# PSUM bank reassignment for the attention phase (three max banks, one accumulator bank, one shared small bank) and interleaving of the stacking transposes with the projection matmuls

A Trainium2 kernel in raw Bass, reviewed for correctness before it was run.

## The reference

~~~python
import numpy as np
import jax
import jax.numpy as jnp
def _softmax(x, axis=-1):
    return jax.nn.softmax(x, axis=axis)
def _gelu(x):
    return jax.nn.gelu(x, approximate=True)
def _silu(x):
    return jax.nn.silu(x)
def _sigmoid(x):
    return jax.nn.sigmoid(x)
def _layernorm(x, axis=-1, eps=1e-05):
    m = jnp.mean(x, axis=axis, keepdims=True)
    v = jnp.var(x, axis=axis, keepdims=True)
    return (x - m) / jnp.sqrt(v + eps)
def _scatter_add(tgt, idx, src, axis=0):
    return tgt.at[idx].add(src)
def _segment_sum(src, seg, n):
    return jax.ops.segment_sum(src, seg, n)
kernel_name = 'mk_recurrent_d1_jaxref_r8_b9789c'
def setup_inputs(seed: int=0):
    np.random.seed(seed)
    _w = jnp.asarray
    def _L0_attn_setup():
        import jax, jax.numpy as jnp
        import numpy as np
        import math
        B, T, D_IN, D_OUT = (2, 256, 512, 512)
        N_HEADS, N_KV = (32, 8)
        HEAD_DIM = D_OUT // N_HEADS
        GROUP_SIZE = N_HEADS // N_KV
        ROPE_BASE = 500000.0
        CTX = 256
        def _rope_tables(head_dim, base, seq_len):
            inv_freq = 1.0 / base ** (jnp.arange(0, head_dim, 2, dtype=jnp.float32) / head_dim)
            t = jnp.arange(seq_len, dtype=jnp.float32)
            freqs = jnp.einsum('i,j->ij', t, inv_freq)
            return (jnp.cos(freqs), jnp.sin(freqs))
        def _apply_rope(x, cos, sin):
            x1, x2 = jnp.split(x, 2, axis=-1)
            c = cos[None, None]
            s = sin[None, None]
            return jnp.concatenate([x1 * c - x2 * s, x1 * s + x2 * c], axis=-1)
        key = jax.random.key(seed)
        ks = jax.random.split(key, 5)
        scale = 0.02
        return {'x': jax.random.normal(ks[0], (B, T, D_IN), dtype=jnp.float32), 'Wq': jax.random.normal(ks[1], (D_IN, D_OUT), dtype=jnp.float32) * scale, 'Wk': jax.random.normal(ks[2], (D_IN, N_KV * HEAD_DIM), dtype=jnp.float32) * scale, 'Wv': jax.random.normal(ks[3], (D_IN, N_KV * HEAD_DIM), dtype=jnp.float32) * scale, 'Wo': jax.random.normal(ks[4], (D_OUT, D_OUT), dtype=jnp.float32) * scale}
    _L0_attn_in = _L0_attn_setup()
    def _L0_ffn_setup():
        import jax, jax.numpy as jnp
        import numpy as np
        GROUP_SIZE = 128
        THRESHOLD = 0.5
        EPS = 1e-08
        def ternary_quantize_groupwise(w):
            out_f, in_f = w.shape
            num_groups = in_f // GROUP_SIZE
            g = w.reshape(out_f, num_groups, GROUP_SIZE)
            scale = jnp.maximum(jnp.mean(jnp.abs(g), axis=-1, keepdims=True), EPS)
            w_norm = g / scale
            q = jnp.where(w_norm > THRESHOLD, 1.0, jnp.where(w_norm < -THRESHOLD, -1.0, 0.0))
            return (q * scale).reshape(out_f, in_f)
        key = jax.random.key(seed)
        k1, k2 = jax.random.split(key)
        x = jax.random.normal(k1, (2, 256, 512), dtype=jnp.float32)
        weight = jax.random.normal(k2, (512, 512), dtype=jnp.float32)
        return {'x': x, 'weight': weight}
    _L0_ffn_in = _L0_ffn_setup()
    _d = {'L0_attn_x': _L0_attn_in['x'], 'L0_attn_Wq': _L0_attn_in['Wq'], 'L0_attn_Wk': _L0_attn_in['Wk'], 'L0_attn_Wv': _L0_attn_in['Wv'], 'L0_attn_Wo': _L0_attn_in['Wo'], 'L0_ffn_weight': _L0_ffn_in['weight']}
    _x0 = _d['L0_attn_x']
    _d['L0_attn_x'] = jax.random.normal(jax.random.fold_in(jax.random.key(seed), 1), (1, 1024, 512), dtype=_x0.dtype)
    del _x0
    return _d
def reference(L0_attn_x, L0_attn_Wq, L0_attn_Wk, L0_attn_Wv, L0_attn_Wo, L0_ffn_weight):
    def _L0_attn_ref(x, Wq, Wk, Wv, Wo):
        import jax, jax.numpy as jnp
        import numpy as np
        import math
        B, T, D_IN, D_OUT = (2, 256, 512, 512)
        N_HEADS, N_KV = (32, 8)
        HEAD_DIM = D_OUT // N_HEADS
        GROUP_SIZE = N_HEADS // N_KV
        ROPE_BASE = 500000.0
        CTX = 256
        def _rope_tables(head_dim, base, seq_len):
            inv_freq = 1.0 / base ** (jnp.arange(0, head_dim, 2, dtype=jnp.float32) / head_dim)
            t = jnp.arange(seq_len, dtype=jnp.float32)
            freqs = jnp.einsum('i,j->ij', t, inv_freq)
            return (jnp.cos(freqs), jnp.sin(freqs))
        def _apply_rope(x, cos, sin):
            x1, x2 = jnp.split(x, 2, axis=-1)
            c = cos[None, None]
            s = sin[None, None]
            return jnp.concatenate([x1 * c - x2 * s, x1 * s + x2 * c], axis=-1)
        b, t, _ = x.shape
        cos, sin = _rope_tables(HEAD_DIM, ROPE_BASE, t)
        q = (x @ Wq).reshape(b, t, N_HEADS, HEAD_DIM).transpose(0, 2, 1, 3)
        k = (x @ Wk).reshape(b, t, N_KV, HEAD_DIM).transpose(0, 2, 1, 3)
        v = (x @ Wv).reshape(b, t, N_KV, HEAD_DIM).transpose(0, 2, 1, 3)
        q = _apply_rope(q, cos, sin)
        k = _apply_rope(k, cos, sin)
        k_h = jnp.repeat(k, GROUP_SIZE, axis=1)
        v_h = jnp.repeat(v, GROUP_SIZE, axis=1)
        scores = jnp.einsum('bhqd,bhkd->bhqk', q, k_h) / math.sqrt(HEAD_DIM)
        causal = jnp.triu(jnp.ones((t, t), dtype=bool), k=1)
        scores = jnp.where(causal[None, None], jnp.finfo(scores.dtype).min, scores)
        attn = jax.nn.softmax(scores, axis=-1)
        ctx = jnp.einsum('bhqk,bhkd->bhqd', attn, v_h)
        ctx = ctx.transpose(0, 2, 1, 3).reshape(b, t, D_OUT)
        return ctx @ Wo
    def _L0_ffn_ref(x, weight):
        import jax, jax.numpy as jnp
        import numpy as np
        GROUP_SIZE = 128
        THRESHOLD = 0.5
        EPS = 1e-08
        def ternary_quantize_groupwise(w):
            out_f, in_f = w.shape
            num_groups = in_f // GROUP_SIZE
            g = w.reshape(out_f, num_groups, GROUP_SIZE)
            scale = jnp.maximum(jnp.mean(jnp.abs(g), axis=-1, keepdims=True), EPS)
            w_norm = g / scale
            q = jnp.where(w_norm > THRESHOLD, 1.0, jnp.where(w_norm < -THRESHOLD, -1.0, 0.0))
            return (q * scale).reshape(out_f, in_f)
        w_q = ternary_quantize_groupwise(weight)
        return jnp.einsum('bsd,od->bso', x, w_q)
    x = L0_attn_x
    xn = _layernorm(x, axis=-1)
    s = _L0_attn_ref(xn, L0_attn_Wq, L0_attn_Wk, L0_attn_Wv, L0_attn_Wo)
    g = _silu(_L0_ffn_ref(xn, L0_ffn_weight))
    x = x + s * g
    return x
_drawn_inputs = setup_inputs
def setup_inputs(seed=0):
    import zlib
    import numpy as np
    out = dict(_drawn_inputs(seed))
    spreads = {}
    factors = {}
    for name, (base, spread) in spreads.items():
        noise = np.random.default_rng([zlib.crc32(name.encode()), seed]).standard_normal(out[name].shape)
        drawn = base * np.exp(spread * noise) if base else spread * noise
        out[name] = jnp.asarray(drawn.astype(out[name].dtype))
    for name, factor in factors.items():
        out[name] = (out[name] * factor).astype(out[name].dtype)
    return out
~~~

## The kernel before

This version passed the check below.

~~~python
from contextlib import ExitStack
import numpy as np
import concourse.bass as bass
from concourse import mybir
F32 = mybir.dt.float32
BF16 = mybir.dt.bfloat16
ALU = mybir.AluOpType
ACT = mybir.ActivationFunctionType
AX = mybir.AxisListType
P = 128
D = 512
DC = D // P
T = 1024
NT = T // P
NH = 32
NG = 8
HG = NH // NG
HD = D // NH
HALF = HD // 2
QK = D + NG * HD
QKV = QK + NG * HD
QKH = NH + NG
NPROD = 6
KS = NPROD * HD
KM = KS + 3
QUANT = 128
NQ = D // QUANT
THRESHOLD = 0.5
SCALE_EPS = 1e-8
LN_EPS = 1e-5
SM_SCALE = 1.0 / float(np.sqrt(HD))
LOWEST = -3.0e38
ROPE_BASE = 500000.0
UNITS = NT * (NT + 1) // 2
SPAN = 512 // P
Q_SLOT = (0, 0, 0, 1, 1, 2)
K_SLOT = (0, 1, 2, 0, 1, 0)
TURN_BANKS = (0, 5)
PROJ_BANKS = (1, 3)
STACK_BANKS = (6, 7)
SCORE_BANKS = (0, 1, 2)
MAX_BANKS = (3, 4)
ACC_BANKS = (5, 6)
ROW_BANK = 7
MERGE_BANK = 3
OUT_BANKS = (4, 7)
PROBS = 4
def first_unit(s):
    return s * (s + 1) // 2
def max_chunks(s):
    return [(half, j) for half in range(s // SPAN + 1) for j in range(HG)]
def chunks_before(s):
    return sum(len(max_chunks(r)) for r in range(s))
CHUNKS = chunks_before(NT)
def attention_steps():
    lead = 14.0
    steps = []
    cost = {}
    for s in range(NT):
        for half, j in max_chunks(s):
            width = min(s + 1 - half * SPAN, SPAN) * P
            cost[s, half, j] = width / 0.96 + 70
    whole, at = sum(cost.values()), 0.0
    for (s, half, j), c in cost.items():
        steps.append((at / whole * UNITS - lead, "max", (s, half, j)))
        at += c
        if (half, j) == max_chunks(s)[-1]:
            steps.append((at / whole * UNITS - lead, "split", (s,)))
            steps.append((at / whole * UNITS - lead + 3.05, "row", (s,)))
    lag = 2.5
    for s in range(NT):
        for kt in range(s + 1):
            u = first_unit(s) + kt
            steps.append((u, "score", (s, kt)))
            steps.append((u + lag, "value", (s, kt)))
        steps.append((u + lag + 0.1, "drain", (s,)))
        steps.append((u + lag + 1.6, "turn", (s,)))
    first = first_unit(NT - 1)
    steps.append((first + SPAN - 1 + lag + 0.2 - UNITS, "load", (0,)))
    steps.append((UNITS - 1 + lag + 0.2 - UNITS, "load", (1,)))
    return sorted(steps, key=lambda x: x[0])
STEPS = attention_steps()
def steps_within(start, stop, spans):
    found = [(time + UNITS * dg, dg, kind, args) for dg in spans for time, kind, args in STEPS
             if start <= time + UNITS * dg < stop]
    return [x[1:] for x in sorted(found, key=lambda x: x[0])]
PROLOGUE = steps_within(-UNITS, 0, (0,))
FIRST_BODY = steps_within(0, UNITS, (0, 1))
BODY = steps_within(0, UNITS, (-1, 0, 1))
LAST_BODY = steps_within(0, UNITS, (-1, 0))
EPILOGUE = steps_within(UNITS, 2 * UNITS, (0,))
def attention(eng, steps):
    def walk(plan, g):
        for dg, kind, args in plan:
            if kind in steps:
                steps[kind](g + dg, *args)
    walk(FIRST_BODY, 0)
    with eng.Fori(1, NG - 1) as g:
        walk(BODY, g)
    walk(LAST_BODY, NG - 1)
    walk(EPILOGUE, NG - 1)
def prologue(steps, linear=None):
    for i, (_, kind, args) in enumerate(PROLOGUE):
        for n in range(1, DC):
            if linear and i == len(PROLOGUE) * (n - 1) // (DC - 1):
                linear(NT - DC + n)
        if kind in steps:
            steps[kind](0, *args)
def wait(eng, sem, value):
    if not isinstance(value, int) or value > 0:
        eng.wait_ge(sem, value)
def pass_waits(eng, sem):
    eng.sem_inc(sem, 1)
def build(nc, x, wq, wk, wv, wo, weight, rope_cos, rope_sin, out):
    with ExitStack() as ctx:
        def sb(name, shape, dt=F32):
            return ctx.enter_context(nc.sbuf_tensor(name, shape, dt))
        def sem(name):
            return ctx.enter_context(nc.semaphore(name))
        x_sb = sb("x_sb", [P, NT, D])
        xn = sb("xn", [P, 2, D])
        xnT = sb("xnT", [P, DC, T])
        w_qkv = sb("w_qkv", [P, DC, QKV])
        w_lin = sb("w_lin", [P, DC, D])
        w_linT = sb("w_linT", [P, DC, D])
        w_out = w_linT
        cos_sb = sb("cos_sb", [P, NT, HD])
        sin_sb = sb("sin_sb", [P, NT, HD])
        gate = sb("gate", [P, NT, D])
        qst = sb("qst", [KM, NG * NT * HG * P], BF16)
        kst = sb("kst", [KM, NG * T], BF16)
        v_all = sb("v_all", [P, NG * NT * HD])
        v_grp = sb("v_grp", [P, NT, 2 * HD])
        ident = sb("ident", [P, P])
        ident_b = sb("ident_b", [P, P], BF16)
        causal = sb("causal", [P, SPAN * P])
        stats = sb("stats", [P, NT, 6])
        mean_var = sb("mean_var", [P, NT, 2])
        var_eps = sb("var_eps", [P, NT])
        std = sb("std", [P, NT])
        rstd = sb("rstd", [P, NT])
        q_sum = sb("q_sum", [P, DC * NQ])
        q_scale = sb("q_scale", [P, DC * NQ])
        q_above = sb("q_above", [P, DC * NQ])
        q_below = sb("q_below", [P, DC * NQ])
        w_pos = sb("w_pos", [P, D])
        w_neg = sb("w_neg", [P, D])
        rope_a = sb("rope_a", [P, QK])
        rope_b = sb("rope_b", [P, QK])
        roped = sb("roped", [P, QK])
        rest = sb("rest", [P, QK])
        parts = sb("parts", [P, 2, QKH, NPROD, HD], BF16)
        tanh_z = sb("tanh_z", [P, 2, D])
        top = sb("top", [P, 2, 2, HG])
        top_rest = sb("top_rest", [P, 2, HG])
        top_parts = sb("top_parts", [P, 2, HG, 3], BF16)
        seen = xn
        probs = w_lin
        drained = sb("drained", [P, 2, P])
        rden = sb("rden", [P, 2, HG])
        attn = xnT[:, :, :].rearrange("p c t -> p (c t)")
        attnT = w_qkv[:, 0:2, 0:D]
        gated = w_qkv[:, 2:4, 0:D]
        bank = ctx.enter_context(nc.psum_tensor("bank", [P, 8, 512], F32))
        banks_flat = bank[:, :, :].rearrange("p b n -> p (b n)")
        x_in = [sem(f"x_in{t}") for t in range(NT)]
        wqkv_in, wout_in, wlin_in, rope_in, out_done = map(sem, ("wqkv_in", "wout_in", "wlin_in", "rope_in", "out_done"))
        zeroed, ident_ready, causal_ready, ones_ready = map(sem, ("zeroed", "ident_ready", "causal_ready", "ones_ready"))
        stats_done, mean_done, eps_done, std_done, rstd_done, xn_done = map(
            sem, ("stats_done", "mean_done", "eps_done", "std_done", "rstd_done", "xn_done"))
        quant_step, signs_done, quant_done = map(sem, ("quant_step", "signs_done", "quant_done"))
        turned, turn_copied, qkv_done = map(sem, ("turned", "turn_copied", "qkv_done"))
        rope_done, roped_done, high_done, rest_done, mid_done, low_done = map(
            sem, ("rope_done", "roped_done", "high_done", "rest_done", "mid_done", "low_done"))
        stacked, stack_out_a, stack_out_v = map(sem, ("stacked", "stack_out_a", "stack_out_v"))
        z_done, tanh_done, gate_done = map(sem, ("z_done", "tanh_done", "gate_done"))
        max_scored, max_taken, split_step, row_turned, row_placed = map(
            sem, ("max_scored", "max_taken", "split_step", "row_turned", "row_placed"))
        v_loaded, scored, exp_done, masked, valued, acc_drained, acc_turned, rden_done, divided = map(
            sem, ("v_loaded", "scored", "exp_done", "masked", "valued", "acc_drained", "acc_turned", "rden_done", "divided"))
        pool_passed, dve_passed = sem("pool_passed"), sem("dve_passed")
        merged, merge_copied, projected, gated_done, summed = map(
            sem, ("merged", "merge_copied", "projected", "gated_done", "summed"))
        def q_rows(p0, p1, g, s, j=0, n=HG):
            return qst[p0:p1, bass.ds(g * (NT * HG * P) + (s * HG + j) * P, n * P)]
        def k_rows(p1, g, kt, n=1):
            return kst[0:p1, bass.ds(g * T + kt * P, n * P)]
        def tile_no(g, s):
            return g * NT + s
        def unit_no(g, s, kt):
            return g * UNITS + first_unit(s) + kt
        def chunk_no(g, s, half, j):
            return g * CHUNKS + chunks_before(s) + half * HG + j
        def heads(ap):
            return ap.rearrange("p (h d) -> p h d", d=HD)
        def z_bank(t):
            return TURN_BANKS[t % 2]
        def stack_src(n, b):
            flat = bank[0:KS, STACK_BANKS[n % 2], :].bitcast(BF16)
            return flat.rearrange("p (g n) -> p g n", g=2 if b < NH // 8 else NG)
        def stack_dst(t, b):
            if b < NH // 8:
                return qst[0:KS, :].rearrange("p (g t n) -> p g t n", g=NG, t=NT)[:, 2 * b:2 * b + 2, t, :]
            return kst[0:KS, :].rearrange("p (g t n) -> p g t n", g=NG, t=NT)[:, :, t, :]
        block = ctx.enter_context(nc.Block())
        @block.sync
        def _(sp):
            x_rows = x.rearrange("a (t p) d -> p (a t) d", p=P)
            for t in range(2):
                sp.dma_start(x_sb[:, t, :], x_rows[:, t, :]).then_inc(x_in[t], 16)
            sp.dma_start(w_qkv[:, :, 0:D], wq.rearrange("(c p) n -> p c n", p=P)).then_inc(wqkv_in, 16)
            sp.dma_start(w_lin[:, :, :], weight.rearrange("(c p) n -> p c n", p=P)).then_inc(wlin_in, 16)
            for t in range(2, NT):
                sp.dma_start(x_sb[:, t, :], x_rows[:, t, :]).then_inc(x_in[t], 16)
            sp.wait_ge(z_done, NT)
            sp.dma_start(w_out[:, :, :], wo.rearrange("(c p) n -> p c n", p=P)).then_inc(wout_in, 16)
            out_rows = out.rearrange("a (t p) d -> p (a t) d", p=P)
            for t in range(NT):
                sp.wait_ge(summed, t + 1)
                sp.dma_start(out_rows[:, t, :], x_sb[:, t, :]).then_inc(out_done, 16)
            sp.wait_ge(out_done, 16 * NT)
        @block.gpsimd
        def _(pool):
            pool.memset(v_grp[:, :, HD:2 * HD], 1.0).then_inc(ones_ready, 1)
            for m in (ident, ident_b, causal):
                pool.memset(m[:, :], 0.0).then_inc(zeroed, 1)
            pool.wait_ge(zeroed, 3)
            for m in (ident, ident_b):
                pool.affine_select(out=m[:, :], in_=m[:, :], compare_op=ALU.not_equal, fill=1.0, base=0,
                                   pattern=[[-1, P]], channel_multiplier=1).then_inc(ident_ready, 1)
            last_tile = causal[:, (SPAN - 1) * P:SPAN * P]
            pool.affine_select(out=last_tile, in_=last_tile, compare_op=ALU.is_ge, fill=LOWEST, base=0,
                               pattern=[[-1, P]], channel_multiplier=1).then_inc(causal_ready, 1)
            pool.wait_ge(causal_ready, 1)
            pool.memset(kst[KS:KM, :], 1.0).then_inc(ones_ready, 1)
            pool.wait_ge(ones_ready, 2)
            def quantise(c):
                pool.wait_ge(signs_done, c + 1)
                pool.tensor_tensor(w_lin[:, c, :], w_pos[:, :], w_neg[:, :], ALU.subtract).then_inc(quant_done, 1)
            quantise(0)
            for t in range(NT):
                pool.wait_ge(rope_done, t + 1)
                if t >= 1:
                    pool.wait_ge(high_done, t)
                pool.tensor_tensor(roped[:, :], rope_a[:, :], rope_b[:, :], ALU.add).then_inc(roped_done, 1)
                if t + 1 < DC:
                    quantise(t + 1)
                pool.wait_ge(mid_done, t + 1)
                stk = parts[:, t % 2]
                pool.tensor_tensor(stk[:, 0:NH, 5, :], heads(rest[:, 0:D]), stk[:, 0:NH, 3, :], ALU.subtract)
                pool.tensor_tensor(stk[:, NH:QKH, 2, :], heads(rest[:, D:QK]), stk[:, NH:QKH, 1, :],
                                   ALU.subtract).then_inc(low_done, 1)
            def split(g, s):
                n = tile_no(g, s)
                pool.wait_ge(max_taken, chunk_no(g, s, *max_chunks(s)[-1]) + 1)
                wait(pool, row_turned, n - 1)
                pass_waits(pool, pool_passed)
                t0, t1 = top[:, s % 2, s // SPAN, :], top_rest[:, s % 2, :]
                part = [top_parts[:, s % 2, :, i] for i in range(3)]
                pool.tensor_scalar(part[0], t0, -1.0, None, ALU.mult).then_inc(split_step, 1)
                pool.wait_ge(split_step, n * 5 + 1)
                pool.tensor_tensor(t1, t0, part[0], ALU.add).then_inc(split_step, 1)
                pool.wait_ge(split_step, n * 5 + 2)
                pass_waits(pool, pool_passed)
                pool.tensor_scalar(part[1], t1, -1.0, None, ALU.mult).then_inc(split_step, 1)
                pool.wait_ge(split_step, n * 5 + 3)
                pool.tensor_tensor(t1, t1, part[1], ALU.add).then_inc(split_step, 1)
                pool.wait_ge(split_step, n * 5 + 4)
                pass_waits(pool, pool_passed)
                pool.tensor_scalar(part[2], t1, -1.0, None, ALU.mult).then_inc(split_step, 1)
            def load(g, half):
                before = first_unit(NT - 1) + SPAN if half == 0 else UNITS
                wait(pool, valued, (g - 1) * UNITS + before)
                n = SPAN * HD
                pool.tensor_copy(v_grp[:, half * SPAN:(half + 1) * SPAN, 0:HD],
                                 heads(v_all[:, bass.ds(g * (2 * n) + half * n, n)])).then_inc(v_loaded, 1)
            def mask(g, s, kt):
                if kt < s:
                    return
                u = unit_no(g, s, kt)
                pool.wait_ge(exp_done, u + 1)
                pass_waits(pool, pool_passed)
                p = probs[:, (first_unit(s) + kt) % PROBS, :].rearrange("p (h q) -> p h q", h=HG)
                pool.affine_select(out=p, in_=p, compare_op=ALU.is_ge, fill=0.0, base=0,
                                   pattern=[[0, HG], [1, P]], channel_multiplier=-1).then_inc(masked, 1)
            steps = {"split": split, "load": load, "score": mask}
            pool.wait_ge(rope_done, NT)
            prologue(steps)
            attention(pool, steps)
        @block.scalar
        def _(act):
            for w, lo, hi in ((wk, D, QK), (wv, QK, QKV)):
                act.dma_start(w_qkv[:, :, lo:hi], w.rearrange("(c p) n -> p c n", p=P)).then_inc(wqkv_in, 16)
            for sbuf, dram in ((cos_sb, rope_cos), (sin_sb, rope_sin)):
                act.dma_start(sbuf[:, :, :], dram).then_inc(rope_in, 16)
            def deviation(t):
                act.wait_ge(eps_done, t + 1)
                act.activation(std[:, t:t + 1], var_eps[:, t:t + 1], ACT.Sqrt).then_inc(std_done, 1)
            turn_count = 0
            def turn_out(dst):
                nonlocal turn_count
                act.wait_ge(turned, turn_count + 1)
                src = bank[:, TURN_BANKS[turn_count % 2], :].rearrange("p (c n) -> p c n", c=DC)
                act.activation(dst, src, ACT.Copy).then_inc(turn_copied, 1)
                turn_count += 1
            def x_out(t):
                turn_out(xnT[:, :, t * P:(t + 1) * P])
            def high(t):
                act.wait_ge(roped_done, t + 1)
                if t >= 2:
                    act.wait_ge(stacked, QKH // 8 * (t - 1))
                stk = parts[:, t % 2]
                q, k = heads(roped[:, 0:D]).unsqueeze(2), heads(roped[:, D:QK]).unsqueeze(2)
                act.activation(stk[:, 0:NH, 0:3, :], q.broadcast_to([P, NH, 3, HD]), ACT.Copy)
                act.activation(stk[:, NH:QKH, 0:4:3, :], k.broadcast_to([P, NG, 2, HD]), ACT.Copy)
                act.activation(stk[:, NH:QKH, 5:6, :], k, ACT.Copy).then_inc(high_done, 1)
            def stack_out(t):
                for b in range(QKH // 8):
                    n = t * (QKH // 8) + b
                    if n % 2 == 0:
                        act.wait_ge(stacked, n + 1)
                        act.activation(stack_dst(t, b), stack_src(n, b), ACT.Copy).then_inc(stack_out_a, 1)
            def z_tanh(t):
                act.wait_ge(z_done, t + 1)
                if t >= 2:
                    act.wait_ge(gate_done, t - 1)
                act.activation(tanh_z[:, t % 2, :], bank[:, z_bank(t), :], ACT.Tanh, scale=0.5).then_inc(tanh_done, 1)
            deviation(0)
            deviation(1)
            x_out(0)
            x_out(1)
            for t in range(NT):
                if t >= 2:
                    stack_out(t - 2)
                if t < NT // 2 - 1:
                    deviation(2 * t + 2)
                    deviation(2 * t + 3)
                    x_out(2 * t + 2)
                    x_out(2 * t + 3)
                high(t)
                if t < DC:
                    turn_out(w_linT[:, :, t * P:(t + 1) * P])
                else:
                    z_tanh(t - DC)
            stack_out(NT - 2)
            z_tanh(NT - DC)
            stack_out(NT - 1)
            def exponential(g, s, kt):
                u = unit_no(g, s, kt)
                k = first_unit(s) + kt
                act.wait_ge(scored, u + 1)
                wait(act, valued, u + 1 - PROBS)
                act.activation(probs[:, k % PROBS, :], bank[:, SCORE_BANKS[k % 3], :], ACT.Exp,
                               scale=SM_SCALE).then_inc(exp_done, 1)
            def place_rows(g, s):
                act.wait_ge(row_turned, tile_no(g, s) + 1)
                act.activation(q_rows(KS, KM, g, s), bank[KS:KM, ROW_BANK, 0:HG * P // 2].bitcast(BF16),
                               ACT.Copy).then_inc(row_placed, 1)
            def drain(g, s):
                n = tile_no(g, s)
                act.wait_ge(valued, unit_no(g, s, s) + 1)
                wait(act, acc_turned, n - 1)
                act.activation(drained[:, s % 2, :], bank[:, ACC_BANKS[s % 2], 0:P], ACT.Copy).then_inc(acc_drained, 1)
            steps = {"score": exponential, "row": place_rows, "drain": drain}
            prologue(steps, z_tanh)
            attention(act, steps)
            for t in range(NT):
                act.wait_ge(merged, t + 1)
                if t >= 2:
                    act.wait_ge(projected, t - 1)
                act.activation(attnT[:, t % 2, :], bank[:, MERGE_BANK, :], ACT.Copy).then_inc(merge_copied, 1)
        @block.vector
        def _(dve):
            def normalise(t):
                dve.wait_ge(x_in[t], 16)
                dve.bn_stats(stats[:, t, :], x_sb[:, t, :]).then_inc(stats_done, 1)
                dve.wait_ge(stats_done, t + 1)
                dve.bn_aggr(mean_var[:, t, :], stats[:, t, :]).then_inc(mean_done, 1)
                dve.wait_ge(mean_done, t + 1)
                dve.tensor_scalar(var_eps[:, t:t + 1], mean_var[:, t, 1:2], LN_EPS, None, ALU.add).then_inc(eps_done, 1)
                dve.wait_ge(std_done, t + 1)
                dve.reciprocal(rstd[:, t:t + 1], std[:, t:t + 1]).then_inc(rstd_done, 1)
                dve.wait_ge(rstd_done, t + 1)
                if t >= 2:
                    dve.wait_ge(turned, x_turns_before(t - 2) + 1)
                dve.tensor_scalar(xn[:, t % 2, :], x_sb[:, t, :], mean_var[:, t, 0:1], rstd[:, t:t + 1],
                                  ALU.subtract, ALU.mult).then_inc(xn_done, 1)
            def quantise(c):
                if c >= 1:
                    dve.wait_ge(quant_done, c)
                for i in range(NQ):
                    n, cols = c * NQ + i, slice(i * QUANT, (i + 1) * QUANT)
                    dve.tensor_scalar(w_pos[:, cols], w_lin[:, c, cols], q_above[:, n:n + 1], q_scale[:, n:n + 1],
                                      ALU.is_gt, ALU.mult)
                    last = dve.tensor_scalar(w_neg[:, cols], w_lin[:, c, cols], q_below[:, n:n + 1],
                                             q_scale[:, n:n + 1], ALU.is_lt, ALU.mult)
                last.then_inc(signs_done, 1)
            normalise(0)
            normalise(1)
            dve.wait_ge(wlin_in, 16)
            dve.tensor_reduce(q_sum[:, :], w_lin[:, :, :].rearrange("p c (n k) -> p (c n) k", k=QUANT), AX.X, ALU.add,
                              apply_absolute_value=True).then_inc(quant_step, 1)
            dve.wait_ge(quant_step, 1)
            dve.tensor_scalar(q_scale[:, :], q_sum[:, :], 1.0 / QUANT, SCALE_EPS, ALU.mult, ALU.max).then_inc(quant_step, 1)
            dve.wait_ge(quant_step, 2)
            dve.tensor_scalar(q_above[:, :], q_scale[:, :], THRESHOLD, None, ALU.mult).then_inc(quant_step, 1)
            dve.tensor_scalar(q_below[:, :], q_scale[:, :], -THRESHOLD, None, ALU.mult).then_inc(quant_step, 1)
            dve.wait_ge(quant_step, 4)
            quantise(0)
            def rotate(t):
                dve.wait_ge(qkv_done, t + 1)
                b = PROJ_BANKS[t % 2] * 512
                qk = heads(banks_flat[:, b:b + QK])
                a, r = heads(rope_a[:, :]), heads(rope_b[:, :])
                def over_heads(table, lo, hi):
                    return table[:, t, lo:hi].unsqueeze(1).broadcast_to([P, QKH, hi - lo])
                dve.tensor_tensor(a, qk, over_heads(cos_sb, 0, HD), ALU.mult)
                dve.tensor_tensor(r[:, :, 0:HALF], qk[:, :, HALF:HD], over_heads(sin_sb, 0, HALF), ALU.mult)
                dve.tensor_tensor(r[:, :, HALF:HD], qk[:, :, 0:HALF], over_heads(sin_sb, HALF, HD), ALU.mult)
                v = v_all[:, :].rearrange("p (g t d) -> p g t d", g=NG, t=NT)[:, :, t, 0:HD]
                dve.tensor_copy(v, heads(banks_flat[:, b + QK:b + QKV])).then_inc(rope_done, 1)
            def mid(t):
                dve.wait_ge(high_done, t + 1)
                if t >= 1:
                    dve.wait_ge(low_done, t)
                stk = parts[:, t % 2]
                dve.tensor_tensor(heads(rest[:, :]), heads(roped[:, :]), stk[:, :, 0, :], ALU.subtract).then_inc(rest_done, 1)
                dve.wait_ge(rest_done, t + 1)
                q, k = heads(rest[:, 0:D]).unsqueeze(2), heads(rest[:, D:QK]).unsqueeze(2)
                dve.tensor_copy(stk[:, 0:NH, 3:5, :], q.broadcast_to([P, NH, 2, HD]))
                dve.tensor_copy(stk[:, NH:QKH, 1:5:3, :], k.broadcast_to([P, NG, 2, HD])).then_inc(mid_done, 1)
            def stack_out(t):
                for b in range(QKH // 8):
                    n = t * (QKH // 8) + b
                    if n % 2 == 1:
                        dve.wait_ge(stacked, n + 1)
                        dve.tensor_copy(stack_dst(t, b), stack_src(n, b)).then_inc(stack_out_v, 1)
            def gating(t):
                dve.wait_ge(tanh_done, t + 1)
                dve.scalar_tensor_tensor(gate[:, t, :], tanh_z[:, t % 2, :], 1.0, bank[:, z_bank(t), :],
                                         ALU.add, ALU.mult).then_inc(gate_done, 1)
            dve.wait_ge(rope_in, 32)
            for t in range(NT):
                rotate(t)
                if t >= 2:
                    stack_out(t - 2)
                if t < NT // 2 - 1:
                    normalise(2 * t + 2)
                    normalise(2 * t + 3)
                if t + 1 < DC:
                    quantise(t + 1)
                mid(t)
                if t >= DC:
                    gating(t - DC)
            stack_out(NT - 2)
            gating(NT - DC)
            stack_out(NT - 1)
            def maximum(g, s, half, j):
                n, c = tile_no(g, s), chunk_no(g, s, half, j)
                dve.wait_ge(max_scored, c + 1)
                if (half, j) == (0, 0):
                    wait(dve, split_step, (n - 1) * 5)
                b = MAX_BANKS[(chunks_before(s) + half * HG + j) % 2]
                tiles = s + 1 - half * SPAN
                to = top[:, s % 2, half, j:j + 1]
                if tiles > SPAN:
                    dve.tensor_reduce(to, bank[:, b, :], AX.X, ALU.max).then_inc(max_taken, 1)
                    return
                start = LOWEST
                if half:
                    dve.wait_ge(max_taken, chunk_no(g, s, 0, j) + 1)
                    start = top[:, s % 2, 0, j:j + 1]
                pass_waits(dve, dve_passed)
                w = tiles * P
                dve.tensor_tensor_reduce(seen[:, b % 2, 0:w], bank[:, b, 0:w], causal[:, SPAN * P - w:], 1.0, start,
                                         ALU.add, ALU.max, to).then_inc(max_taken, 1)
            def divide(g, s):
                n = tile_no(g, s)
                dve.wait_ge(acc_turned, n + 1)
                res = bank[:, ACC_BANKS[s % 2], P:2 * P].rearrange("p (h d) -> p h d", h=HG)
                r = rden[:, s % 2, :]
                dve.reciprocal(r, res[:, :, HD]).then_inc(rden_done, 1)
                dve.wait_ge(rden_done, n + 1)
                to = attn[:, bass.ds(g * (HG * HD) + s * D, HG * HD)]
                dve.tensor_tensor(heads(to), res[:, :, 0:HD], r.unsqueeze(2).broadcast_to([P, HG, HD]),
                                  ALU.mult).then_inc(divided, 1)
            dve.wait_ge(causal_ready, 1)
            steps = {"max": maximum, "turn": divide}
            prologue(steps, gating)
            attention(dve, steps)
            for t in range(NT):
                dve.wait_ge(projected, t + 1)
                dve.scalar_tensor_tensor(gated[:, t % 2, :], bank[:, OUT_BANKS[t % 2], :], 0.5, gate[:, t, :],
                                         ALU.mult, ALU.mult).then_inc(gated_done, 1)
                dve.wait_ge(gated_done, t + 1)
                dve.tensor_tensor(x_sb[:, t, :], gated[:, t % 2, :], x_sb[:, t, :], ALU.add).then_inc(summed, 1)
        @block.tensor
        def _(pe):
            turn_count = 0
            def turn(src):
                nonlocal turn_count
                wait(pe, turn_copied, turn_count - 1)
                for c in range(DC):
                    last = pe.transpose(bank[:, TURN_BANKS[turn_count % 2], c * P:(c + 1) * P],
                                        src[:, c * P:(c + 1) * P], ident[:, :])
                last.then_inc(turned, 1)
                turn_count += 1
            def x_turn(t):
                pe.wait_ge(xn_done, t + 1)
                turn(xn[:, t % 2, :])
            def project(t):
                pe.wait_ge(turn_copied, x_turns_before(t) + 1)
                if t >= 2:
                    pe.wait_ge(rope_done, t - 1)
                b = PROJ_BANKS[t % 2]
                for lo, hi, dst in ((0, D, b), (D, QKV, b + 1)):
                    for c in range(DC):
                        last = pe.matmul(bank[:, dst, 0:hi - lo], xnT[:, c, t * P:(t + 1) * P], w_qkv[:, c, lo:hi],
                                         start=(c == 0), stop=(c == DC - 1))
                last.then_inc(qkv_done, 1)
            def linear(t):
                if t == 0:
                    pe.wait_ge(turn_copied, turn_count)
                if t >= 2:
                    pe.wait_ge(gate_done, t - 1)
                for c in range(DC):
                    last = pe.matmul(bank[:, z_bank(t), :], xnT[:, c, t * P:(t + 1) * P], w_linT[:, c, :],
                                     start=(c == 0), stop=(c == DC - 1))
                last.then_inc(z_done, 1)
            def stack(t):
                pe.wait_ge(low_done, t + 1)
                pe.wait_ge(mid_done, t + 1)
                pe.wait_ge(high_done, t + 1)
                for b in range(QKH // 8):
                    n = t * (QKH // 8) + b
                    wait(pe, stack_out_v if n % 2 else stack_out_a, n // 2)
                    dst = bank[0:KS, STACK_BANKS[n % 2], :].bitcast(BF16)
                    for i in range(8):
                        last = pe.transpose(dst[:, i * P:(i + 1) * P],
                                            parts[:, t % 2, 8 * b + i].rearrange("p n d -> p (n d)"), ident_b[:, :])
                    last.then_inc(stacked, 1)
            pe.wait_ge(ident_ready, 2)
            x_turn(0)
            x_turn(1)
            pe.wait_ge(wqkv_in, 48)
            for t in range(NT):
                project(t)
                if t >= 2:
                    stack(t - 2)
                if t < NT // 2 - 1:
                    x_turn(2 * t + 2)
                    x_turn(2 * t + 3)
                if t < DC:
                    pe.wait_ge(quant_done, t + 1)
                    turn(w_lin[:, t, :])
                else:
                    linear(t - DC)
            stack(NT - 2)
            linear(NT - DC)
            stack(NT - 1)
            def score_for_max(g, s, half, j):
                c = chunks_before(s) + half * HG + j
                wait(pe, max_taken, chunk_no(g, s, half, j) - 1)
                n = min(s + 1 - half * SPAN, SPAN)
                pe.matmul(bank[:, MAX_BANKS[c % 2], 0:n * P], q_rows(0, KS, g, s, j, 1), k_rows(KS, g, half * SPAN, n),
                          start=True, stop=True).then_inc(max_scored, 1)
            def turn_rows(g, s):
                n = tile_no(g, s)
                pe.wait_ge(split_step, (n + 1) * 5)
                wait(pe, row_placed, n)
                dst = bank[KS:KM, ROW_BANK, 0:HG * P // 2].bitcast(BF16)
                for j in range(HG):
                    last = pe.transpose(dst[:, j * P:(j + 1) * P], top_parts[:, s % 2, j, :], ident_b[:, :])
                last.then_inc(row_turned, 1)
            def score(g, s, kt):
                u, k = unit_no(g, s, kt), first_unit(s) + kt
                if kt == 0:
                    pe.wait_ge(row_placed, tile_no(g, s) + 1)
                wait(pe, exp_done, u - 2)
                pe.matmul(bank[:, SCORE_BANKS[k % 3], :], k_rows(KM, g, kt), q_rows(0, KM, g, s),
                          start=True, stop=True).then_inc(scored, 1)
            def value(g, s, kt):
                u, k = unit_no(g, s, kt), first_unit(s) + kt
                if kt == 0:
                    wait(pe, divided, tile_no(g, s) - 1)
                if (s, kt) in ((0, 0), (SPAN, SPAN)):
                    pe.wait_ge(v_loaded, 2 * g + 1 + (s > 0))
                pe.wait_ge(exp_done, u + 1)
                if kt == s:
                    pe.wait_ge(masked, tile_no(g, s) + 1)
                for j in range(HG):
                    last = pe.matmul(bank[j * 2 * HD:(j + 1) * 2 * HD, ACC_BANKS[s % 2], 0:P], v_grp[:, kt, :],
                                     probs[:, k % PROBS, j * P:(j + 1) * P], start=(kt == 0), stop=(kt == s))
                last.then_inc(valued, 1)
            def turn_back(g, s):
                pe.wait_ge(acc_drained, tile_no(g, s) + 1)
                pe.transpose(bank[:, ACC_BANKS[s % 2], P:2 * P], drained[:, s % 2, :], ident[:, :]).then_inc(acc_turned, 1)
            steps = {"max": score_for_max, "row": turn_rows, "score": score, "value": value, "turn": turn_back}
            pe.wait_ge(stack_out_a, NT * (QKH // 8) // 2)
            pe.wait_ge(stack_out_v, NT * (QKH // 8) // 2)
            pe.wait_ge(ones_ready, 2)
            prologue(steps, linear)
            pe.wait_ge(gate_done, NT)
            attention(pe, steps)
            pe.wait_ge(wout_in, 16)
            def merge(t):
                pe.wait_ge(divided, tile_no(NG - 1, t) + 1)
                wait(pe, merge_copied, t)
                for c in range(DC):
                    last = pe.transpose(bank[:, MERGE_BANK, c * P:(c + 1) * P],
                                        attn[:, t * D + c * P:t * D + (c + 1) * P], ident[:, :])
                last.then_inc(merged, 1)
            merge(0)
            for t in range(NT):
                if t + 1 < NT:
                    merge(t + 1)
                pe.wait_ge(merge_copied, t + 1)
                wait(pe, gated_done, t - 1)
                for c in range(DC):
                    last = pe.matmul(bank[:, OUT_BANKS[t % 2], :], attnT[:, t % 2, c * P:(c + 1) * P], w_out[:, c, :],
                                     start=(c == 0), stop=(c == DC - 1))
                last.then_inc(projected, 1)
def x_turns_before(t):
    return t + max(0, t // 2 - 1)
def rope_tables():
    inv = (1.0 / ROPE_BASE ** (np.arange(0, HD, 2, dtype=np.float32) / np.float32(HD))).astype(np.float32)
    freqs = np.arange(T, dtype=np.float32)[:, None] * inv[None, :]
    cos, sin = np.cos(freqs).astype(np.float32), np.sin(freqs).astype(np.float32)
    def by_tile(a):
        return np.ascontiguousarray(a.reshape(NT, P, HD).transpose(1, 0, 2))
    return by_tile(np.concatenate([cos, cos], 1)), by_tile(np.concatenate([-sin, sin], 1))
_INS = ["L0_attn_x", "L0_attn_Wq", "L0_attn_Wk", "L0_attn_Wv", "L0_attn_Wo", "L0_ffn_weight"]
def kernel(**inputs):
    import concourse.bacc as bacc
    from concourse.bass_utils import run_bass_kernel_spmd
    nc = bacc.Bacc("TRN2", target_bir_lowering=False, num_devices=1)
    arrays = {name: np.ascontiguousarray(inputs[name]) for name in _INS}
    arrays["rope_cos"], arrays["rope_sin"] = rope_tables()
    args = [nc.dram_tensor(name, a.shape, mybir.dt.from_np(a.dtype), kind="ExternalInput").ap()
            for name, a in arrays.items()]
    out = nc.dram_tensor("out", (1, T, D), F32, kind="ExternalOutput").ap()
    build(nc, *args, out)
    got = run_bass_kernel_spmd(nc, [arrays], core_ids=[0])
    return got.results[0]["out"]
~~~

## The change

The change gives the row-maximum stage a third PSUM bank, so the tensor engine can run further ahead of the vector engine. To free that bank, the value accumulator shrinks to one bank, and the row transposes share another bank with the transposed results. Waits derived from the static step schedule guard the shared bank. Before attention, the bf16 stacking transposes are spread between the projection and linear matmuls, and one more linear tile moves ahead of the attention prologue.

~~~diff
--- before.py
+++ after.py
@@ -38,11 +38,11 @@
 TURN_BANKS = (0, 5)
 PROJ_BANKS = (1, 3)
 STACK_BANKS = (6, 7)
 SCORE_BANKS = (0, 1, 2)
-MAX_BANKS = (3, 4)
-ACC_BANKS = (5, 6)
-ROW_BANK = 7
+MAX_BANKS = (3, 4, 7)
+ACC_BANK = 5
+SMALL_BANK = 6
 MERGE_BANK = 3
 OUT_BANKS = (4, 7)
 PROBS = 4
 def first_unit(s):
@@ -88,8 +88,12 @@
 FIRST_BODY = steps_within(0, UNITS, (0, 1))
 BODY = steps_within(0, UNITS, (-1, 0, 1))
 LAST_BODY = steps_within(0, UNITS, (-1, 0))
 EPILOGUE = steps_within(UNITS, 2 * UNITS, (0,))
+def issued_before(kind, at):
+    return sum(time + UNITS * dg < at for dg in (-1, 0, 1) for time, k, _ in STEPS if k == kind) - NT
+def time_of(kind, s):
+    return next(time for time, k, args in STEPS if k == kind and args == (s,))
 def attention(eng, steps):
     def walk(plan, g):
         for dg, kind, args in plan:
             if kind in steps:
@@ -100,11 +104,10 @@
     walk(LAST_BODY, NG - 1)
     walk(EPILOGUE, NG - 1)
 def prologue(steps, linear=None):
     for i, (_, kind, args) in enumerate(PROLOGUE):
-        for n in range(1, DC):
-            if linear and i == len(PROLOGUE) * (n - 1) // (DC - 1):
-                linear(NT - DC + n)
+        if linear and i in (0, len(PROLOGUE) // 2):
+            linear(NT - 2 + (i > 0))
         if kind in steps:
             steps[kind](0, *args)
 def wait(eng, sem, value):
     if not isinstance(value, int) or value > 0:
@@ -153,9 +156,9 @@
         tanh_z = sb("tanh_z", [P, 2, D])
         top = sb("top", [P, 2, 2, HG])
         top_rest = sb("top_rest", [P, 2, HG])
         top_parts = sb("top_parts", [P, 2, HG, 3], BF16)
-        seen = xn
+        seen = w_qkv[:, 0:3, 0:D]
         probs = w_lin
         drained = sb("drained", [P, 2, P])
         rden = sb("rden", [P, 2, HG])
         attn = xnT[:, :, :].rearrange("p c t -> p (c t)")
@@ -344,8 +347,9 @@
                     z_tanh(t - DC)
             stack_out(NT - 2)
             z_tanh(NT - DC)
             stack_out(NT - 1)
+            z_tanh(NT - DC + 1)
             def exponential(g, s, kt):
                 u = unit_no(g, s, kt)
                 k = first_unit(s) + kt
                 act.wait_ge(scored, u + 1)
@@ -353,15 +357,15 @@
                 act.activation(probs[:, k % PROBS, :], bank[:, SCORE_BANKS[k % 3], :], ACT.Exp,
                                scale=SM_SCALE).then_inc(exp_done, 1)
             def place_rows(g, s):
                 act.wait_ge(row_turned, tile_no(g, s) + 1)
-                act.activation(q_rows(KS, KM, g, s), bank[KS:KM, ROW_BANK, 0:HG * P // 2].bitcast(BF16),
+                act.activation(q_rows(KS, KM, g, s), bank[KS:KM, SMALL_BANK, 0:HG * P // 2].bitcast(BF16),
                                ACT.Copy).then_inc(row_placed, 1)
             def drain(g, s):
                 n = tile_no(g, s)
                 act.wait_ge(valued, unit_no(g, s, s) + 1)
                 wait(act, acc_turned, n - 1)
-                act.activation(drained[:, s % 2, :], bank[:, ACC_BANKS[s % 2], 0:P], ACT.Copy).then_inc(acc_drained, 1)
+                act.activation(drained[:, s % 2, :], bank[:, ACC_BANK, 0:P], ACT.Copy).then_inc(acc_drained, 1)
             steps = {"score": exponential, "row": place_rows, "drain": drain}
             prologue(steps, z_tanh)
             attention(act, steps)
             for t in range(NT):
@@ -440,11 +444,11 @@
                 dve.scalar_tensor_tensor(gate[:, t, :], tanh_z[:, t % 2, :], 1.0, bank[:, z_bank(t), :],
                                          ALU.add, ALU.mult).then_inc(gate_done, 1)
             dve.wait_ge(rope_in, 32)
             for t in range(NT):
+                if t >= 2:
+                    stack_out(t - 2)
                 rotate(t)
-                if t >= 2:
-                    stack_out(t - 2)
                 if t < NT // 2 - 1:
                     normalise(2 * t + 2)
                     normalise(2 * t + 3)
                 if t + 1 < DC:
@@ -454,14 +458,16 @@
                     gating(t - DC)
             stack_out(NT - 2)
             gating(NT - DC)
             stack_out(NT - 1)
+            gating(NT - DC + 1)
             def maximum(g, s, half, j):
                 n, c = tile_no(g, s), chunk_no(g, s, half, j)
                 dve.wait_ge(max_scored, c + 1)
                 if (half, j) == (0, 0):
                     wait(dve, split_step, (n - 1) * 5)
-                b = MAX_BANKS[(chunks_before(s) + half * HG + j) % 2]
+                i = (chunks_before(s) + half * HG + j) % 3
+                b = MAX_BANKS[i]
                 tiles = s + 1 - half * SPAN
                 to = top[:, s % 2, half, j:j + 1]
                 if tiles > SPAN:
                     dve.tensor_reduce(to, bank[:, b, :], AX.X, ALU.max).then_inc(max_taken, 1)
@@ -471,14 +477,14 @@
                     dve.wait_ge(max_taken, chunk_no(g, s, 0, j) + 1)
                     start = top[:, s % 2, 0, j:j + 1]
                 pass_waits(dve, dve_passed)
                 w = tiles * P
-                dve.tensor_tensor_reduce(seen[:, b % 2, 0:w], bank[:, b, 0:w], causal[:, SPAN * P - w:], 1.0, start,
+                dve.tensor_tensor_reduce(seen[:, i, 0:w], bank[:, b, 0:w], causal[:, SPAN * P - w:], 1.0, start,
                                          ALU.add, ALU.max, to).then_inc(max_taken, 1)
             def divide(g, s):
                 n = tile_no(g, s)
                 dve.wait_ge(acc_turned, n + 1)
-                res = bank[:, ACC_BANKS[s % 2], P:2 * P].rearrange("p (h d) -> p h d", h=HG)
+                res = bank[:, SMALL_BANK, 0:P].rearrange("p (h d) -> p h d", h=HG)
                 r = rden[:, s % 2, :]
                 dve.reciprocal(r, res[:, :, HD]).then_inc(rden_done, 1)
                 dve.wait_ge(rden_done, n + 1)
                 to = attn[:, bass.ds(g * (HG * HD) + s * D, HG * HD)]
@@ -507,69 +513,77 @@
                 turn_count += 1
             def x_turn(t):
                 pe.wait_ge(xn_done, t + 1)
                 turn(xn[:, t % 2, :])
-            def project(t):
+            def project(t, stacks=None):
                 pe.wait_ge(turn_copied, x_turns_before(t) + 1)
                 if t >= 2:
                     pe.wait_ge(rope_done, t - 1)
                 b = PROJ_BANKS[t % 2]
                 for lo, hi, dst in ((0, D, b), (D, QKV, b + 1)):
                     for c in range(DC):
+                        if stacks is not None and (lo == 0 or c == 0):
+                            stack(stacks, c + DC * (lo > 0))
                         last = pe.matmul(bank[:, dst, 0:hi - lo], xnT[:, c, t * P:(t + 1) * P], w_qkv[:, c, lo:hi],
                                          start=(c == 0), stop=(c == DC - 1))
                 last.then_inc(qkv_done, 1)
-            def linear(t):
+            def linear(t, stacks=None):
                 if t == 0:
                     pe.wait_ge(turn_copied, turn_count)
                 if t >= 2:
                     pe.wait_ge(gate_done, t - 1)
                 for c in range(DC):
+                    if stacks is not None:
+                        stack(stacks, c)
                     last = pe.matmul(bank[:, z_bank(t), :], xnT[:, c, t * P:(t + 1) * P], w_linT[:, c, :],
                                      start=(c == 0), stop=(c == DC - 1))
                 last.then_inc(z_done, 1)
-            def stack(t):
-                pe.wait_ge(low_done, t + 1)
-                pe.wait_ge(mid_done, t + 1)
-                pe.wait_ge(high_done, t + 1)
-                for b in range(QKH // 8):
-                    n = t * (QKH // 8) + b
-                    wait(pe, stack_out_v if n % 2 else stack_out_a, n // 2)
-                    dst = bank[0:KS, STACK_BANKS[n % 2], :].bitcast(BF16)
-                    for i in range(8):
-                        last = pe.transpose(dst[:, i * P:(i + 1) * P],
-                                            parts[:, t % 2, 8 * b + i].rearrange("p n d -> p (n d)"), ident_b[:, :])
-                    last.then_inc(stacked, 1)
+            def stack(t, b):
+                if b == 0:
+                    pe.wait_ge(low_done, t + 1)
+                    pe.wait_ge(mid_done, t + 1)
+                    pe.wait_ge(high_done, t + 1)
+                n = t * (QKH // 8) + b
+                wait(pe, stack_out_v if n % 2 else stack_out_a, n // 2)
+                dst = bank[0:KS, STACK_BANKS[n % 2], :].bitcast(BF16)
+                for i in range(8):
+                    last = pe.transpose(dst[:, i * P:(i + 1) * P],
+                                        parts[:, t % 2, 8 * b + i].rearrange("p n d -> p (n d)"), ident_b[:, :])
+                last.then_inc(stacked, 1)
             pe.wait_ge(ident_ready, 2)
             x_turn(0)
             x_turn(1)
             pe.wait_ge(wqkv_in, 48)
             for t in range(NT):
-                project(t)
-                if t >= 2:
-                    stack(t - 2)
+                project(t, t - 2 if t >= 2 else None)
                 if t < NT // 2 - 1:
                     x_turn(2 * t + 2)
                     x_turn(2 * t + 3)
                 if t < DC:
                     pe.wait_ge(quant_done, t + 1)
                     turn(w_lin[:, t, :])
                 else:
                     linear(t - DC)
-            stack(NT - 2)
-            linear(NT - DC)
-            stack(NT - 1)
+            linear(NT - DC, NT - 2)
+            stack(NT - 2, DC)
+            linear(NT - DC + 1, NT - 1)
+            stack(NT - 1, DC)
             def score_for_max(g, s, half, j):
                 c = chunks_before(s) + half * HG + j
-                wait(pe, max_taken, chunk_no(g, s, half, j) - 1)
+                wait(pe, max_taken, chunk_no(g, s, half, j) - 2)
                 n = min(s + 1 - half * SPAN, SPAN)
-                pe.matmul(bank[:, MAX_BANKS[c % 2], 0:n * P], q_rows(0, KS, g, s, j, 1), k_rows(KS, g, half * SPAN, n),
+                pe.matmul(bank[:, MAX_BANKS[c % 3], 0:n * P], q_rows(0, KS, g, s, j, 1), k_rows(KS, g, half * SPAN, n),
                           start=True, stop=True).then_inc(max_scored, 1)
+            def small_bank_free(g, kind, s):
+                at = time_of(kind, s)
+                rows = g * NT + issued_before("row", at)
+                wait(pe, row_placed, min(rows, NG * NT) if isinstance(g, int) else rows)
+                wait(pe, divided, g * NT + issued_before("turn", at))
             def turn_rows(g, s):
                 n = tile_no(g, s)
                 pe.wait_ge(split_step, (n + 1) * 5)
-                wait(pe, row_placed, n)
-                dst = bank[KS:KM, ROW_BANK, 0:HG * P // 2].bitcast(BF16)
+                small_bank_free(g, "row", s)
+                dst = bank[KS:KM, SMALL_BANK, 0:HG * P // 2].bitcast(BF16)
                 for j in range(HG):
                     last = pe.transpose(dst[:, j * P:(j + 1) * P], top_parts[:, s % 2, j, :], ident_b[:, :])
                 last.then_inc(row_turned, 1)
             def score(g, s, kt):
@@ -581,21 +595,22 @@
                           start=True, stop=True).then_inc(scored, 1)
             def value(g, s, kt):
                 u, k = unit_no(g, s, kt), first_unit(s) + kt
                 if kt == 0:
-                    wait(pe, divided, tile_no(g, s) - 1)
+                    wait(pe, acc_drained, tile_no(g, s))
                 if (s, kt) in ((0, 0), (SPAN, SPAN)):
                     pe.wait_ge(v_loaded, 2 * g + 1 + (s > 0))
                 pe.wait_ge(exp_done, u + 1)
                 if kt == s:
                     pe.wait_ge(masked, tile_no(g, s) + 1)
                 for j in range(HG):
-                    last = pe.matmul(bank[j * 2 * HD:(j + 1) * 2 * HD, ACC_BANKS[s % 2], 0:P], v_grp[:, kt, :],
+                    last = pe.matmul(bank[j * 2 * HD:(j + 1) * 2 * HD, ACC_BANK, 0:P], v_grp[:, kt, :],
                                      probs[:, k % PROBS, j * P:(j + 1) * P], start=(kt == 0), stop=(kt == s))
                 last.then_inc(valued, 1)
             def turn_back(g, s):
                 pe.wait_ge(acc_drained, tile_no(g, s) + 1)
-                pe.transpose(bank[:, ACC_BANKS[s % 2], P:2 * P], drained[:, s % 2, :], ident[:, :]).then_inc(acc_turned, 1)
+                small_bank_free(g, "turn", s)
+                pe.transpose(bank[:, SMALL_BANK, 0:P], drained[:, s % 2, :], ident[:, :]).then_inc(acc_turned, 1)
             steps = {"max": score_for_max, "row": turn_rows, "score": score, "value": value, "turn": turn_back}
             pe.wait_ge(stack_out_a, NT * (QKH // 8) // 2)
             pe.wait_ge(stack_out_v, NT * (QKH // 8) // 2)
             pe.wait_ge(ones_ready, 2)
~~~

## The check

The check is the build for the chip, then a run in the instruction-level simulator with its race detector on. The run must end, and the outputs must be finite and agree with the reference within bounds. The ways it can end:

A. it passes
B. a data race: two accesses to the same memory (SBUF, PSUM or DRAM) that nothing orders, a PSUM bank conflict among them
C. a semaphore race: a wait that different increments can meet, or an increment or clear that is not ordered with a wait and can change what the wait sees
D. deadlock or hang: instructions wait on each other for ever, whether the build finds the cycle, the simulator stops, or the run times out
E. NaN or inf turns up in an output or on the way
F. wrong values: finite, but they differ from the reference by more than the check allows
G. a read of memory that was never written or still holds another tile's data, or an access out of bounds
H. the build refuses the kernel: no space, an operand or instruction that the hardware rules do not allow, or a check of the builder such as low-precision accumulation
I. the chip stops the program with an error

## The review, before the run

**Shared bank 6 (`SMALL_BANK`), the highest risk.** PE writes it in `turn_rows` (partitions 96–98) and in `turn_back` (all partitions). ACT reads it in `place_rows` and DVE reads it in `divide`. Before each write, `small_bank_free` waits on `row_placed` and `divided`.

The step times are:
- Rows of s0–s7: −9.65, −7.50, −4.50, −0.65, 4.50, 10.50, 17.35, 25.05.
- Turns of s0–s7: 4.1, 6.1, 9.1, 13.1, 18.1, 24.1, 31.1, 39.1.

The counts that follow are:
- Row s waits `row_placed >= 8g+s`. Its `divided` offsets are −2, −2, −1, −1, 1, 3, 4, 6.
- Turn s waits `divided >= 8g+s`. For turn 0 the row offset is 4, for turn 6 it is 10, and for turn 7 it is 12.
- Each count equals the number of steps already issued in the common order, so every earlier reader is covered and no wait points forward.
- At g=7, turn 6 and turn 7 would ask for 66 and 68; `min(rows, NG * NT)` caps both at 64.
- Inside `Fori` the largest turn group is 6. Turn 6 asks for 58, and group 7's rows 0 and 1 come earlier in the same body.
- At g=0 the nonpositive values are integers and are skipped.

**Accumulator bank 5.** `wait(pe, acc_drained, tile_no(g, s))` requires every earlier tile to be drained before `start`. The drain of s−1 is at u+2.6 and the first value of s is at u+3.5, so the wait looks backward. Linear tiles 5 and 7 also use bank 5. `pe.wait_ge(gate_done, NT)` closes them before any value step, and the prologue holds no value step.

**Max banks 3, 4, 7.** There are 48 chunks per group, divisible by 3, so the rotation continues across loop trips. `max_taken >= c-2` means chunk c−3, the last user of the bank, is done. `seen` uses the same index, so its overwrite is ordered through `max_scored`. Bank 7's stack readers finish before `pe.wait_ge(stack_out_v, ...)` = 20. Its later use in `OUT_BANKS` follows the final `split_step >= 320`, which itself follows all 384 `max_taken` increments.

**`seen` in `w_qkv`.** The last weight reads precede `qkv_done` of tile 7, which DVE awaits in `rotate`. `attnT` and `gated` alias the same bytes but are written only after `merged` and `projected`. Both follow the last maximum through Pool and PE.

**Stack interleaving.** `project` emits b=0..3 in the first half and b=4 at `c == 0` of the second half. `linear` emits 0..3, followed by an explicit `stack(..., DC)`. All 40 stacks are issued, 20 drained by ACT and 20 by DVE.
- In `project(2)`, n=2 needs `stack_out_a >= 1` and n=3 needs `stack_out_v >= 1`. ACT's `stack_out(0)` opens its trip 2. DVE's `stack_out` now comes before `rotate`, which is required because `qkv_done` follows the stacks.
- In the tail, n=32 needs ACT's copy of n=30, which comes after `z_tanh(3)` and depends on the already issued `linear(3)`.
- n=37 needs DVE's copy of n=35, after `gating(4)`. That needs `z_tanh(4)`, whose `linear(4)` and `stack(6,4)` are already issued. No cycle appears.
- The accumulation groups in banks 0–5 are disjoint from stack banks 6 and 7. The PSUM page of the Trainium skill limits a `first_mm` clear to its own bank and quadrants.

**Gating tail.** Linear, tanh and gating each cover tiles 0–7 once: 0–3 in the loop, 4 and 5 after it, 6 and 7 in the prologue at the same indices on all three engines. `gate_done >= t-1` protects both the z bank and the tanh slot.

**Rest.**
- `parts` reuse still waits on `stacked`.
- The `rope_a` rewrite is still ordered by `mid`.
- Shapes `[P,3,512]` and `[P,128]` fit.
- The arithmetic is unchanged, and no SBUF is added.

The least trusted place is `small_bank_free`, whose counts depend on schedule times. Worked through, they hold. A smaller doubt is the longer run of waits before one PE instruction.

A 0.89, B 0.04, C 0.01, D 0.03, E 0.005, F 0.01, G 0.005, H 0.01, I 0.00

Forecast: A.

## The result

The version passed the check.

## An earlier try

An earlier version of this change deadlocked:

~~~text
DeadlockException: Deadlock detected!
simulate(): machine quiescent with 55 timeline(s) still parked — deadlock:
  core 0 I-118: parked on SemWait { wait: SyncWait { sync_type: semaphore, id: 129, ant_name: Some("rope_done"), wait_mode: sem_ge_imm, wait_value: Some(3), wait_reg: None }, receive_overhead_ns: 8 }
  core 0 I-1653: parked on SemWait { wait: SyncWait { sync_type: semaphore, id: 128, ant_name: Some("qkv_done"), wait_mode: sem_ge_imm, wait_value: Some(3), wait_reg: None }, receive_overhead_ns: 7 }
  core 0 I-1654: parked on DeviceAcquire { device: Engine { engine: DVE, component: WAIT_STAGE }, role: OTHER, parts: DeviceParts { mask: 65535, mode: 0 } }
  core 0 I-1655: parked on DeviceAcquire { device: Engine { engine: DVE, component: WAIT_STAGE }, role: OTHER, parts: DeviceParts { mask: 65535, mode: 0 } }
  core 0 I-1656: parked on DeviceAcquire { device: Engine { engine: DVE, component: WAIT_STAGE }, role: OTHER, parts: DeviceParts { mask: 65535, mode: 0 } }
  core 0 I-1658: parked on DeviceAcquire { device: Engine { engine: DVE, component: WAIT_STAGE }, role: OTHER, parts: DeviceParts { mask: 65535, mode: 0 } }
[cut]
~~~

From that version to this one:

~~~diff
--- before.py
+++ after.py
@@ -445,9 +445,9 @@
                                          ALU.add, ALU.mult).then_inc(gate_done, 1)
             dve.wait_ge(rope_in, 32)
             for t in range(NT):
+                if t >= 2:
+                    stack_out(t - 2)
                 rotate(t)
-                if t >= 2:
-                    stack_out(t - 2)
                 if t < NT // 2 - 1:
                     normalise(2 * t + 2)
                     normalise(2 * t + 3)
@@ -575,7 +575,8 @@
                           start=True, stop=True).then_inc(max_scored, 1)
             def small_bank_free(g, kind, s):
                 at = time_of(kind, s)
-                wait(pe, row_placed, g * NT + issued_before("row", at))
+                rows = g * NT + issued_before("row", at)
+                wait(pe, row_placed, min(rows, NG * NT) if isinstance(g, int) else rows)
                 wait(pe, divided, g * NT + issued_before("turn", at))
             def turn_rows(g, s):
                 n = tile_no(g, s)
~~~

## Why

**The stack interleaving, which the earlier try decides.** In trip 2, `project(2, 0)` issues `stack(0, b)` between its matmuls, and only its last matmul carries `last.then_inc(qkv_done, 1)`. Tile 0 has n = 0 to 4. By `wait(pe, stack_out_v if n % 2 else stack_out_a, n // 2)`, n = 3 needs `stack_out_v >= 1`, which is the vector engine's copy of n = 1.

In the earlier try, vector trip 2 ran `rotate(2)` first and `stack_out(0)` second. PE's n = 3 wait stands before the matmul that raises `qkv_done` to 3. The vector engine's `qkv_done >= 3` wait stands before the copy of n = 1. So PE waited for that copy, while the vector engine waited for PE's third `qkv_done`.

The report fits. It shows `qkv_done` parked at 3 with vector instructions queued behind it, and `rope_done` parked at 3. The second matches Pool's `pool.wait_ge(rope_done, t + 1)` at t = 2. The list is cut and PE's own line is not printed, so that side comes from the code.

This version puts `stack_out(t - 2)` ahead of `rotate(t)`. Those copies need only `stacked`, raised inside `project(t)` before its end. `project(t)` itself asks for `turn_copied >= x_turns_before(t) + 1` and `rope_done >= t - 1`, and `stack` for the copy two stacks earlier and for work of tile t − 2. From trip 2 on, ACT already opened each trip with `stack_out(t - 2)`.

**The same pattern in the tail.** `linear(5, 7)` must pass n = 38, which needs `stack_out_a >= 19`, ACT's copy of n = 36. ACT runs `stack_out(NT - 1)` before `z_tanh(NT - DC + 1)`, so the copy does not depend on the end of `linear(5)`. With those two swapped, ACT would wait for `z_done` 6 while PE waited for ACT (not run).

**Bank 6.** PE writes it for rows and for turns; ACT reads the rows and the vector engine reads the turns. `small_bank_free` makes each write wait for every earlier row and turn in schedule order, counted from the same step times that order the code.
- Row s asks for `row_placed >= 8g + s`.
- Turn s asks for `divided >= 8g + s`, plus the rows issued before it.
- Row 4, at 4.50, follows turn 0, at 4.1, and so asks for `divided >= 8g + 1`. One less would let it overwrite part of turn 0, on partitions 96 to 98, unread (not run).

**The end of the schedule.** Turns 6 and 7 count 10 and 12 rows, because rows of the next group come before them. At g = 7 that asks for 66 and 68, but only 64 rows exist. `min(rows, NG * NT)` holds both at 64. The earlier try lacked this cap, but it stopped in trip 2, so no run shows the cap's absence alone. By the count, the uncapped wait could never be met.

**Bank 5.** One accumulator is enough because `wait(pe, acc_drained, tile_no(g, s))` requires every earlier tile to be drained before the next starts. The drain sits at u + 2.6, the next tile's first value at u + 3.5, so the wait looks backward. Keeping the old `divided` wait at n − 1 would not have ordered tile n − 1's drain before tile n's first write (not run).

**Banks 3, 4 and 7.** Chunk c waits for `max_taken >= c - 2`, so chunk c − 3 has been read. The bank index is taken within a group, and 48 chunks divide by 3, so the rotation continues across groups. `seen` moved to three slots of `w_qkv`, whose last read as weights precedes the eighth `qkv_done`, awaited in `rotate(7)`. Two-slot `xn` has no index 2.

**Not settled.** The pass covers all of this together. Only the vector engine's order was tried the other way, in a version that also lacked the cap. No timing is shown, so whether the third max bank helps is open.

## On a chip

Nothing shown ran on a chip, and no timing is shown. The Trainium skill's "PSUM — Partial Sum Buffer" says the chip does not arbitrate two engines on one bank and quadrant but raises an error and can return wrong data, so bank 6, used by three engines, rests wholly on the waits in the code.

## The review in hindsight

The forecast was right. The step that decided it was the trace of `project(2)`: "n=2 needs `stack_out_a >= 1` and n=3 needs `stack_out_v >= 1`", followed by "DVE's `stack_out` now comes before `rotate`, which is required because `qkv_done` follows the stacks." That is the cycle the earlier try hit, derived from the code alone.

The count of the shared bank was also sound. It recomputed the step times, found that turns 6 and 7 would ask for 66 and 68, and saw that `min(rows, NG * NT)` keeps them reachable. The earlier try lacked that line too.

One real gap is small. The tail was closed for n=32 and n=37, but n = 38 was not worked out. It needs ACT's copy of n = 36, and it holds only because `z_tanh(NT - DC + 1)` comes after `stack_out(NT - 1)`. The verdict "No cycle appears" therefore covered more than the listed cases. The review also put the least trust in `small_bank_free`, while the one failure shown lay in the interleaving.

## What to carry to other kernels

When work is moved between the instructions of a group whose last instruction raises a semaphore, every wait inside the moved work now stands before that increment. Go through each other engine and check that it serves those waits before it waits for the group's end, as `stack_out` must come before `rotate` here. When a wait value is counted from a periodic schedule, evaluate it for the last period too and compare it with the total number of increments that exist.
